# A change to a kernel

A Trainium2 kernel in raw Bass. Each change is traced through the code before it is run; then its result is given, and at the end why.

## The inputs

The reference program's inputs, by name, type and shape:

~~~text
L0_attn_x: float32 [16, 256, 128]
L0_attn_W1: float32 [128, 128]
L0_attn_b1: float32 [128]
L0_attn_W2: float32 [128, 128]
L0_attn_b2: float32 [128]
L0_attn_Wg: float32 [3072, 128]
L0_attn_bg: float32 [3072]
L0_attn_Wo: float32 [128, 1024]
L0_attn_bo: float32 [128]
L0_ffn_keys: float32 [16, 128]
L0_ffn_w1: float32 [16, 512, 128]
L0_ffn_b1: float32 [16, 512]
L0_ffn_w2: float32 [16, 128, 512]
L0_ffn_b2: float32 [16, 128]
L0_ffn_rw: float32 [16, 128]
L0_ffn_rb: float32 [16]
L1_attn_Wq: float32 [128, 128]
L1_attn_Wk: float32 [128, 128]
L1_attn_Wv: float32 [128, 128]
L1_attn_Wo: float32 [128, 128]
L1_attn_bo: float32 [128]
L1_attn_Aq: float32 [16, 128]
L1_attn_Bq: float32 [128, 16]
L1_attn_Ak: float32 [16, 128]
L1_attn_Bk: float32 [128, 16]
L1_attn_Av: float32 [16, 128]
L1_attn_Bv: float32 [128, 16]
L1_attn_Ao: float32 [16, 128]
L1_attn_Bo: float32 [128, 16]
L1_ffn_wf: float32 [128, 128]
L1_ffn_uf: float32 [128, 128]
L1_ffn_bf: float32 [128]
L1_ffn_wi: float32 [128, 128]
L1_ffn_ui: float32 [128, 128]
L1_ffn_bi: float32 [128]
L1_ffn_wc: float32 [128, 128]
L1_ffn_uc: float32 [128, 128]
L1_ffn_bc: float32 [128]
L1_ffn_wo: float32 [128, 128]
L1_ffn_uo: float32 [128, 128]
L1_ffn_bo: float32 [128]
L1_ffn_in_c: float32 [128]
~~~

## The kernel

This version passes the check below. Parts that the changes do not touch are left out, as marked.

~~~python
import concourse.bass as bass
from concourse import mybir
from contextlib import ExitStack
DT = mybir.dt
fp32, bf16, i32, u32 = DT.float32, DT.bfloat16, DT.int32, DT.uint32
ACT = mybir.ActivationFunctionType
ALU = mybir.AluOpType
B, N, D = 16, 256, 128
TOK = B * N
TT = N // 128
H, DH = 16, 64
PAIRS = H // 2
# ... lines 13 to 16 left out
H1, DH1 = 16, 8
SCALE1 = DH1 ** -0.5
RANK, LORA = 16, 1.0 / 16
NPART = 3
MROW = 64
NMAX = NPART * H // 2
# ... lines 23 to 40 left out
class Tally:
    FULL = 3
    def __init__(self, offsets):
        self.offsets = offsets
    def before(self, b, k=0):
        if not isinstance(b, int):
            n = len(self.offsets)
            return n * b + (self.before(self.FULL) - n * self.FULL + k)
        takes_place = [(c, n, any(0 <= c + o < B for o in offs)) for c in range(-3, b + 1) for n, offs in enumerate(self.offsets)]
        return sum(t for c, n, t in takes_place if (c, n) < (b, k))
# ... lines 51 to 74 left out
def build(nc, t, out):
    ctx = ExitStack()
    with ctx:
        def sb(name, shape, dt=fp32, c=ctx):
            return c.enter_context(nc.sbuf_tensor(name, shape, dt))
        def sem(name):
            return ctx.enter_context(nc.semaphore(name))
        psum = ctx.enter_context(nc.psum_tensor("psum", [128, 8 * 512], fp32))
        bank = [psum[:, i * 512:(i + 1) * 512] for i in range(8)]
        ident = sb("ident", [128, 128])
        x_all = sb("x_all", [128, B * TT, D])
# ... lines 86 to 166 left out
        cwqk = sb("cwqk", [128, 2, D])
# ... lines 168 to 171 left out
        gcol = sb("gcol", [128, 4])
# ... lines 173 to 176 left out
        qst = [sb("qst0", [128, H, N], bf16), sb("qst1", [128, H, N], bf16),
               spare[:, 2 * B * N:2 * B * N + H * N // 2].bitcast(bf16).rearrange("q (h n) -> q h n", h=H)]
        kst = [sb("kst0", [128, H, N], bf16), sb("kst1", [128, H, N], bf16),
               spare[:, 2 * B * N + H * N // 2:2 * B * N + H * N].bitcast(bf16).rearrange("q (h n) -> q h n", h=H)]
        shift = qst[0][:, :, :].rearrange("q h n -> q (h n)").bitcast(fp32).rearrange("q (n e) -> q n e", e=E)
        v32 = sb("v32", [128, 3, TT, H, 32])
        xo_all = spare[:, 0:B * N].rearrange("q (t d) -> q t d", d=D)
        pc = spare[:, B * N:2 * B * N].rearrange("q (s h j n) -> q s h j n", s=4, h=2, j=TT)
        c2 = sb("c2", [128, N])
# ... lines 186 to 197 left out
        acc, res2 = sums[:, 0:TT, :], sums[:, TT:2 * TT, :]
        x2c = sb("x2c", [128, TT, D])
        x2T = sb("x2T", [128, 3, N])
        parts = sb("parts", [128, NPART, 2 * N], bf16)
# ... lines 202 to 207 stand in the diff
        otok = sb("otok", [128, TT, D])
        oT = sb("oT", [128, N])
        x3c = sb("x3c", [128, TT, D])
        x3T = sb("x3T", [128, N])
        tf = sb("tf", [128, N])
        ti = sb("ti", [128, N])
        tg = sb("tg", [128, N])
# ... lines 215 to 223 left out
        TI, DN = [bank[4], bank[7]], [bank[5], bank[6]]
        S0, S1, PTA, PTB, OTB, J, Y, M = bank
# ... lines 226 to 228 left out
        plan_d = nc.dram_tensor("plan_d", (128, 4), i32, kind="Internal").ap()
        names = """w_in xT_in0 xT_in1 xT_in2 xT_in3 wg_in rest_in x_in wall_in cst cst2 went_on hA_mm hA_act hB_mm h_ready
            qk_mm q_ev k_ev v_mm v_ev hv_ready
            scores shifted_ready exps rinv_ready pn_ready pt_mm ptA_ev ptB_ev pv_mm ot_ev wo_mm yT_ev
# ... lines 233 to 239 stand in the diff
        def pair(b, p, off=0):
            return 8 * b + (p + off)
        def is_pair(b, p, off):
            return 0 <= 8 * b + p + off < 8 * B if isinstance(b, int) else True
        def is_batch(b, off):
            return 0 <= b + off < B if isinstance(b, int) else True
        def need(eng, name, n):
            if not isinstance(n, int) or n > 0:
                eng.wait_ge(s[name], n)
        def need_alone(eng, name, n):
            if not isinstance(n, int) or n > 0:
                eng.wait_ge(s[name], n)
                eng.sem_inc(s["went_on"], 1)
        GROUPS = B // 4
        def group(c):
            return [x[:, 8 * c:8 * c + 8, :].rearrange("q (k i) d -> q k i d", i=TT) for x in (xo_all, x_all)]
        def per_batch(v):
            return v[:, :, :].rearrange("q (o i) d -> q o i d", o=1).to_broadcast([128, 4, TT, D])
        def has(b, off):
# ... lines 259 to 277 stand in the diff
            return 0 <= 4 * i + p + off < NT if isinstance(i, int) else True
        def pad(eng, e):
            at = eng.value_load(pad_at[0:1, e:e + 1], min_val=0, max_val=DUMMY) if e < E else DUMMY
            eng.dma_start(xs[bass.ds(at, GT), :], zrow[:, :]).then_inc(s["pad_in"], 16)
# ... lines 282 to 284 left out
        def _(sp):
            def load(dst, src, signal):
                dst = dst[:, :, :] if len(dst.shape) == 3 else dst[:, :]
                sp.dma_start(dst, t[src]).then_inc(s[signal], 16)
            for dst, src in ((w1, "w1T"), (w2, "w2T"), (cols, "colsA")):
                load(dst, src, "w_in")
            for c in range(4):
                sp.dma_start(hT[:, c * (TOK // 4):(c + 1) * (TOK // 4)], t["xT"][:, c * (TOK // 4):(c + 1) * (TOK // 4)]).then_inc(s[f"xT_in{c}"], 16)
            load(wg, "wgT", "wg_in")
            for dst, src in ((ident, "ident"), (bv, "bvB"), (keysT, "keysT"), (rwT, "rwT"), (rconst, "rbB"), (wo, "woT")):
                load(dst, src, "rest_in")
            sp.dma_start(x_all[:, :, :], t["x"].rearrange("(n p) d -> p n d", p=128)).then_inc(s["x_in"], 16)
            load(wall[:, :, 0:WA + FC * D + 1], "wall", "wall_in")
            sp.wait_ge(s["plan_ready"], 1)
            sp.dma_start(plan_d, plan2[:, :, :].rearrange("q k c -> q (k c)")).then_inc(s["plan_out"], 16)
            sp.wait_ge(s["zrow_ready"], 1)
            for e in range(3):
                pad(sp, e)
            sp.wait_ge(s["plan_out"], 16)
            sp.dma_start(plan[:, :], plan_d.rearrange("(o t) c -> o (t c)", o=1)).then_inc(s["plan_in"], 16)
            for e in range(3, E // 2):
                pad(sp, e)
            sp.wait_ge(s["plan_in"], 16)
            sp.wait_ge(s["pad_in"], 16 * (E + 1))
            sp.wait_ge(s["a_done"], 4)
            def row_of(n):
                at = 2 * n + 1
                src = plan[0:1, at:at + 1] if isinstance(n, int) else plan[0:1, bass.ds(at, 1)]
                return sp.value_load(src, min_val=0, max_val=DUMMY)
            def load_rows(n, buf):
                need_alone(sp, "tin_mm", n - 3)
                sp.dma_start(xg[:, buf, :], xs[bass.ds(row_of(n), GT), :]).then_inc(s[f"xg_in{buf}"], 16)
            def store_rows(n, buf):
                need_alone(sp, "yrow_ready", n + 2)
                need_alone(sp, "ys_out", 8 * n)
                sp.dma_start(ys[bass.ds(n * GT, 2 * GT), :].rearrange("(a p) d -> p a d", a=2), yrow[:, buf:buf + 2, :]).then_inc(s["ys_out"], 16)
            for n in range(4):
                load_rows(n, n)
            def body(i):
# ... lines 324 to 329 left out
                if isinstance(i, int) and i == 0:
                    for dst, src in ((cw, "cw"), (lora_a, "lora_a"), (lora_b, "lora_b"), (gw, "gw"), (gu, "gu"), (gcol, "gcol"),
                                     (bo1, "bo1"), (bo2, "bo2")):
                        load(dst, src, "cw_in")
# ... lines 334 to 339 stand in the diff
                    need_alone(sp, "stk", 16 * NSTK * (b + 2))
                    for w in range(2):
                        sp.dma_start(qkd[w].rearrange("a r n -> r a n"), parts[:, :, w * N:(w + 1) * N]).then_inc(s["qkd_out"], 16)
                    need_alone(sp, "qkd_out", 32 * (b + 3))
                    need_alone(sp, "st_full", 8 * b)
                    rows = qkd.rearrange("w a (d h) n -> w (a d) h n", h=H1)
                    n = 0
                    for qa in range(NPART):
                        count = NPART - qa
                        sp.dma_start(kst[load][DH1 * n:DH1 * (n + count), :, :], rows[1, 0:DH1 * count, :, :]).then_inc(s["stk"], 16)
# ... lines 350 to 355 stand in the diff
                sp.wait_ge(s["fin_ready"], c + 1)
                sp.dma_start(out[c * 4 * N:(c + 1) * 4 * N, :].rearrange("(n p) d -> p n d", p=128), x_all[:, 8 * c:8 * c + 8, :]).then_inc(s["out_done"], 16)
            sp.wait_ge(s["out_done"], 16 * B // 4)
        @block.gpsimd
        def _(pool):
# ... lines 361 to 384 left out
            def body(b):
                for p in range(8):
                    if p == 3 and is_batch(b, 1):
                        need(pool, "v_mm", 4 * b + 4)
                        g.tensor_copy(hV[:, :], hT[:, bass.ds((b + 1) * N, N)]).then_inc(s["hv_ready"], 1)
                    if p == 4 and is_batch(b, -1):
                        need_alone(pool, "var_ready", b)
                        g.tensor_tensor(rstd[:, :], veps[:, :], minus_half[:, 0:TT], ALU.pow).then_inc(s["pow_ready"], 1)
                    if p == 5 and is_batch(b, -1):
                        need(pool, "x1c_ready", b)
                        g.tensor_copy(x_all[:, bass.ds((b - 1) * TT, TT), :], x1c[:, :, :]).then_inc(s["x1_kept"], 1)
                    if p < 4 and is_batch(b, -2):
                        if p == 0:
                            need_alone(pool, "pos_ready", b - 1)
# ... lines 399 to 402 left out
                    if is_pair(b, p, 0):
                        par = p % 2
                        for h in range(2):
                            need_alone(pool, "rinv_ready", 2 * pair(b, p) + (h + 1))
                            for it in range(TT):
                                n = 2 * h + it
                                x = P[:, par, it, h, 0:(N - WINDOW if it == 0 else N)]
                                g.tensor_scalar(x, x, rinv[:, par, n:n + 1], None, ALU.mult).then_inc(s["pn_ready"], 1)
            batch_loop(pool, 2, B - 1, 3, body)
            pool.wait_ge(s["scat"], 16 * B * TT * TOPK)
# ... lines 413 to 452 left out
            g.memset(v32[:, :, :, :, DH1:DH1 + 1], 1.0).then_inc(s["cleared"], 1)
# ... lines 454 to 456 left out
            g.drain().then_inc(s["cleared"], 1)
            pool.wait_ge(s["ys_out"], 8 * NT)
            def fetch(b):
                if has(b, 4):
                    g.tensor_copy(posc[:, :], pos_all[:, bass.ds((b + 4) * TT * TOPK, TT * TOPK)]).then_inc(s["posc_ready"], 1)
                    need_alone(pool, "posc_ready", b + 5)
                    need_alone(pool, "comb_done", b + 4)
                    for n in range(TT * TOPK):
                        g.indirect_dma_start(out=yk[:, n, :], out_offset=None, in_=ys,
                                             in_offset=bass.IndirectOffsetOnAxis(posc[:, n:n + 1], 0)).then_inc(s["yk_in"], 16)
            def keep(b):
                if has(b, 3) or has(b, -1):
                    n = TT * (has(b, 3) + has(b, -1))
                    need_alone(pool, "var2_ready", b + 4)
                    g.tensor_tensor(rstd2[:, 0, 0:n], ve2[:, 0, 0:n], minus_half[:, 0:n], ALU.pow).then_inc(s["pow2_ready"], 1)
                if has(b, -1):
                    need(pool, "x3_ready", b)
                    g.tensor_copy(x_all[:, bass.ds((b - 1) * TT, TT), :], x3c[:, :, :]).then_inc(s["x3_kept"], 1)
                if has(b, 3):
                    need_alone(pool, "x2_ready", b + 4)
                    g.tensor_tensor(x_all[:, bass.ds((b + 3) * TT, TT), :], x2c[:, :, :],
                                    bo1[:, :].rearrange("q (o d) -> q o d", o=1).to_broadcast([128, TT, D]), ALU.add).then_inc(s["x2_kept"], 1)
            def weigh(b):
                if has(b, 4):
                    need(pool, "yk_in", 16 * TT * TOPK * (b + 5))
                    g.tensor_copy(gcur[:, :], gate_all[:, bass.ds(b + 4, 1), :].rearrange("q o k -> q (o k)"))
                    g.drain()
                    g.tensor_tensor(yk[:, :, :], yk[:, :, :], gcur[:, :].rearrange("q (n o) -> q n o", o=1).to_broadcast([128, TT * TOPK, D]), ALU.mult)
# ... lines 485 to 490 left out
                    g.tensor_tensor(acc, acc, x_all[:, bass.ds((b + 4) * TT, TT), :], ALU.add).then_inc(s["comb_done"], 1)
            def clear_rows(b, slot):
                if has(b, 2):
                    need_alone(pool, "st_full", 8 * b)
# ... lines 495 to 512 stand in the diff
            g.tensor_tensor(xo, xo, per_batch(state), ALU.add).then_inc(s["h_pre_last"], 1)
            for c in range(GROUPS):
                if c == 1:
                    pool.wait_ge(s["h_act"], GROUPS)
# ... lines 517 to 520 left out
        def _(pe):
            mm = nc.tensor.matmul
            pe.wait_ge(s["w_in"], 48)
            def qk(b, p, n):
# ... lines 525 to 528 left out
                tok = hT[:, bass.ds(c * N, N)] if not isinstance(c, int) else hT[:, c * N:(c + 1) * N]
                mm(J[:, 0:N], wg[:, r * 128:(r + 1) * 128], tok, start=True, stop=True)
                mm(J[:, N:2 * N], wg[:, H * DH + r * 128:H * DH + (r + 1) * 128], tok, start=True, stop=True).then_inc(s["qk_mm"], 1)
            def vproj(nv, half, jt):
                need(pe, "v_ev", nv)
                c0 = 2 * H * DH + half * 512
                mm(M[:, :], hV[:, jt * 128:(jt + 1) * 128], wg[:, c0:c0 + 512], start=True, stop=True).then_inc(s["v_mm"], 1)
            for c in range(NCH + 1):
                if c < NCH:
# ... lines 538 to 541 left out
                    mm(bank[c % 2][:, :], w1[:, :], hT[:, c * 512:(c + 1) * 512], start=True, stop=True).then_inc(s["hA_mm"], 1)
                if c >= 1:
# ... lines 544 to 546 left out
                    mm(bank[2 + c % 2][:, :], w2[:, :], h1[:, (c - 1) % 2, :], start=True, stop=True).then_inc(s["hB_mm"], 1)
# ... lines 548 to 554 left out
            mm(M[:, 0:E], ones[:, :], ksq[:, :], start=True, stop=True).then_inc(s["ksq_ready"], 1)
# ... lines 556 to 560 left out
            def body(b):
                for p in range(8):
# ... lines 563 to 591 left out
                    if is_pair(b, p, -3):
# ... lines 593 to 596 left out
                        mm(Y[:, 0:N], wo[:, r, :], OT[:, par1, :], start=(r == 0), stop=(r == 7)).then_inc(s["wo_mm"], 1)
# ... lines 598 to 620 left out
            def after_attention(b, p):
# ... lines 622 to 634 left out
                if p == 7:
# ... lines 636 to 642 left out
                    mm(M[:, 2 * E:3 * E], onesb[:, :], mask[:, 1, :], start=False, stop=True).then_inc(s["m_r"], 1)
            batch_loop(pe, 2, B - 1, 2, body)
            pe.wait_ge(s["wall_in"], 16)
            for e in range(E):
                b2 = wall[:, e, WA + FC * D:WA + FC * D + 1].to_broadcast([128, D])
                mm(psum[:, e * D:(e + 1) * D], b2, ident[:, :], start=True, stop=True).then_inc(s["b2_mm"], 1)
            pe.drain().then_inc(s["a_done"], 1)
            pe.wait_ge(s["a_done"], 4)
            def rows_in(n, buf, loads):
                need(pe, f"xg_in{buf}", loads)
                need(pe, "xgT_ready", n - 1)
                nc.tensor.transpose(TI[buf % 2][:, 0:GT], xg[:, buf, :], ident[:, :]).then_inc(s["tin_mm"], 1)
            rows_in(0, 0, 16)
            rows_in(1, 1, 16)
            def tiles(i):
                if isinstance(i, int) and i == 1:
                    pe.wait_ge(s["cw_in"], 128)
                    pe.wait_ge(s["xgT_ready"], 6)
                    for k in range(4):
                        last = mm(MIS[1][:, k * D:(k + 1) * D], lora_a[:, k, :], lora_b[:, k, :], start=True, stop=True)
                    last.then_inc(s["lora_mm"], 1)
                for p in range(4):
                    n, two = 4 * i + p, p % 2
                    if is_tile(i, p, 0):
# ... lines 667 to 669 left out
                        for f in range(FC):
                            at = (f // 2) * 512 + (f % 2) * GT
                            mm(UP[two][:, at:at + GT], wA[:, p, f * 128:(f + 1) * 128], xgT[:, p, :], start=True, stop=True).then_inc(s["up_mm"], 1)
                    if isinstance(i, int) and i == 1 and p == 1:
                        pe.wait_ge(s["c_set"], 1)
                    if is_tile(i, p, 2):
                        rows_in(n + 2, (p + 2) % 4, 16 * (i + (p + 2) // 4) + 16)
                    if is_tile(i, p, -2):
# ... lines 678 to 681 left out
                        for f in range(FC):
                            last = mm(DN[two][:, 0:D], hid[:, m, f, :], wB[:, m, f * D:(f + 1) * D], start=(f == 0), stop=(f == FC - 1))
                        last.then_inc(s["dn_mm"], 1)
            batch_loop(pe, 2, NT // 4 - 1, 2, tiles)
            pe.wait_ge(s["c_set"], 1)
            pe.wait_ge(s["cleared"], 2)
            def attention(b, par):
                nxt = (par + 1) % 3
# ... lines 690 to 699 stand in the diff
                                last = mm(ST[:, (2 * k + jt) * N:(2 * k + jt + 1) * N], kst[par][:, 2 * p + k, jt * 128:(jt + 1) * 128],
                                          qst[par][:, 2 * p + k, :], start=True, stop=True)
                        last.then_inc(s["st_full"], 1)
                    off, j = quad(b, p)
# ... lines 704 to 709 stand in the diff
                                hd = 4 * j + r
                                last = mm(OB[32 * r:32 * r + 32, 0:N], v32[:, vpar, jt, hd, :], pc[:, hd // 2 % 4, r % 2, jt, :],
                                          start=(jt == 0), stop=(jt == TT - 1))
# ... lines 713 to 753 stand in the diff
                            need(pe, "x2_ready", b + 4)
                            for it in range(TT):
                                last = nc.tensor.transpose(shared(TX)[:, it * 128:(it + 1) * 128], x2c[:, it, :], ident[:, :])
                        if has(b, -1):
# ... lines 758 to 764 stand in the diff
                    return
                if p == 0:
                    need(pe, "rows_clear", b + 2)
                    need(pe, "stk", 16 * NSTK * (b + 2))
                for h in (2 * p, 2 * p + 1):
                    need(pe, "max_done", H1 * (b + 1) + (h - 2))
                    for it in range(TT):
                        last = mm(SB[(nxt + h) % 3][:, it * N:(it + 1) * N], qst[nxt][:, h, it * 128:(it + 1) * 128],
                                  kst[nxt][:, h, :], start=True, stop=True)
                    last.then_inc(s["s_full"], 1)
            def maxima_T(b, use, half, n):
                need_free(pe, b, use)
                need_alone(pe, "nm_ready", n)
                for it in range(TT):
                    last = nc.tensor.transpose(shared(use).bitcast(bf16)[0:NPART * H1 // 2, it * 128:(it + 1) * 128],
                                               nmx[:, it, half, :, :].rearrange("q a h -> q (a h)"), identb[:, :])
                last.then_inc(s[f"full{use[0]}"], 1)
            def gates(b, use):
                need_free(pe, b, use)
                for n, k in enumerate((0, 1) if use == GA else (2,)):
                    mm(shared(use)[:, n * N:(n + 1) * N], gw[:, k, :], x3T[:, :], start=True, stop=False)
                    last = mm(shared(use)[:, n * N:(n + 1) * N], gu[:, k, :], c2[:, :], start=False, stop=True)
                if use == GB:
                    for it in range(TT):
                        last = mm(shared(use)[:, N + it * D:N + (it + 1) * D], x3T[:, it * 128:(it + 1) * 128], gw[:, 3, :], start=True, stop=True)
                last.then_inc(s[f"full{use[0]}"], 1)
            attention_loop(pe, attention)
            pe.wait_ge(s["scan_done"], B + 1)
            for it in range(TT):
                last = mm(SB[0][:, it * D:(it + 1) * D], c2[:, it * 128:(it + 1) * 128], gu[:, 3, :], start=True, stop=True)
            last.then_inc(s["state_mm"], 1)
        @block.scalar
        def _(act):
            sc = nc.scalar
            act.wait_ge(s["w_in"], 48)
            def qk_evac(b, p, n):
                r = (p + 7) % 8
                need(act, "qk_mm", n + 1)
                sc.activation(qT[:, r, :], J[:, 0:N], ACT.Identity, bias=cols[:, 3 + r:4 + r]).then_inc(s["q_ev"], 1)
                sc.activation(kT[:, r, :], J[:, N:2 * N], ACT.Identity, bias=cols[:, 3 + PAIRS + r:4 + PAIRS + r]).then_inc(s["k_ev"], 1)
            for c in range(NCH + 1):
                if c < NCH:
# ... lines 807 to 809 left out
                    sc.activation(h1[:, c % 2, :], bank[c % 2][:, :], ACT.Silu, bias=cols[:, 0:1]).then_inc(s["hA_act"], 1)
                if c >= 1:
                    act.wait_ge(s["hB_mm"], c)
                    sc.activation(hT[:, (c - 1) * 512:c * 512], bank[2 + c % 2][:, :], ACT.Identity, bias=cols[:, 1:2]).then_inc(s["h_ready"], 1)
# ... lines 814 to 817 left out
            def body(b):
                for p in range(8):
# ... lines 820 to 825 left out
                    if is_pair(b, p, -2):
                        need(act, "pt_mm", 2 * pair(b, p, -1))
                        need(act, "pv_mm", pair(b, p, -3))
                        sc.activation(PT[:, par, 1, WINDOW:2 * N], PTB[:, WINDOW:2 * N], ACT.Copy).then_inc(s["ptB_ev"], 1)
                    if p == 5 and is_batch(b, -1):
                        need(act, "m_x", b)
                        sc.activation(x1T[:, :], M[:, 0:N], ACT.Copy).then_inc(s["x1T_ready"], 1)
                    if is_pair(b, p, 0):
                        need(act, "pt_mm", 2 * pair(b, p) - 2 if not isinstance(b, int) or 8 * b + p > 1 else 0)
                        for h in range(2):
                            for it in range(TT):
# ... lines 837 to 839 left out
                                last = sc.activation(P[:, par, it, h, 0:w], shifted[:, par, it, h, 0:w], ACT.Exp, scale=-1.0,
                                                     bias=least[:, par, n:n + 1], accum_out=rowsum[:, par, n:n + 1])
# ... lines 842 to 844 left out
                    if p == 5 and is_batch(b, -1):
                        for it in range(TT):
                            sc.activation(sqj[:, :], x1c[:, it, :], ACT.Square, accum_out=xsq[:, it:it + 1]).then_inc(s["xsq_ready"], 1)
                            need(act, "xsq_ready", 2 * b - 1 + it)
                    if is_pair(b, p, -2):
                        need(act, "pv_mm", pair(b, p, -1))
                        need(act, "wo_mm", pair(b, p, -3))
                        sc.activation(OT[:, par, :], OTB[:, 0:N], ACT.Copy).then_inc(s["ot_ev"], 1)
                    if p == 2 and is_batch(b, -1):
                        need(act, "wo_mm", 8 * b)
                        need(act, "m_y", b - 1)
                        sc.activation(yT[:, :], Y[:, 0:N], ACT.Identity, bias=cols[:, 2:3]).then_inc(s["yT_ev"], 1)
            batch_loop(act, 2, B - 1, 2, body)
            for k in range(0, E, 4):
                act.wait_ge(s["b2_mm"], k + 4)
                sc.copy(wall[:, k:k + 4, WA + FC * D:WCOLS], psum[:, k * D:(k + 4) * D].rearrange("q (e d) -> q e d", e=4))
# ... lines 861 to 866 left out
            def tiles(i):
                for p in range(4):
                    n, two = 4 * i + p, p % 2
                    if is_tile(i, p, 0):
                        need(act, "dn_mm", n - 3)
                        for f in range(FC):
                            at = (f // 2) * 512 + (f % 2) * GT
                            need(act, "up_mm", 4 * n + (2 * (f // 2) + 2))
                            sc.activation(hid[:, p, f, :], UP[two][:, at:at + GT], ACT.Gelu, bias=wA[:, p, F + f:F + f + 1]).then_inc(s["hid_ready"], 1)
            batch_loop(act, 2, NT // 4 - 1, 2, tiles)
            def attention(b, par):
                for p in range(8):
                    off, j = quad(b, p)
                    if has(b, 0):
                        need(act, "st_full", 8 * b + p + 1)
                        need(act, "pv_full", 4 * b + (p // 2 - 1))
# ... lines 883 to 903 stand in the diff
                        sc.activation(parts[:, 0, :], shared(QK)[:, :], ACT.Copy).then_inc(s["a1_ready"], 1)
# ... lines 905 to 930 stand in the diff
                    act.wait_ge(s["h_pre"], c + 1)
                else:
                    act.wait_ge(s["h_pre_last"], 1)
                sc.activation(xo_all[:, 8 * c:8 * c + 8, :], xo_all[:, 8 * c:8 * c + 8, :], ACT.Tanh).then_inc(s["h_act"], 1)
            for c in range(GROUPS):
                act.wait_ge(s["scale_ready"], c + 1)
                for k in range(8):
                    x = x_all[:, 8 * c + k, :]
                    last = sc.activation(x, x, ACT.Identity, scale=rstd2[:, c, k:k + 1], bias=shift2[:, c, k:k + 1])
                last.then_inc(s["fin_ready"], 1)
        @block.vector
        def _(dve):
            v = nc.vector
            dve.wait_ge(s["rest_in"], 96)
            v.tensor_tensor(ksq[:, :], keysT[:, :], keysT[:, :], ALU.mult)
            v.scalar_tensor_tensor(rmat[:, :], keysT[:, :], 2.0, rwT[:, :], ALU.mult, ALU.add)
            v.drain()
            dve.wait_ge(s["cst"], 9)
            v.tensor_scalar(first_row[:, :], first_row[:, :], 16.0, None, ALU.mult).then_inc(s["rmat_ready"], 1)
            dve.wait_ge(s["ksq_ready"], 1)
            v.tensor_tensor(rconst[:, :], rconst[:, :], M[:, 0:E], ALU.subtract).then_inc(s["rmat_ready"], 1)
# ... lines 952 to 955 left out
            def values(n, half, jt):
                need(dve, "v_mm", n)
                cs = slice(512 * half, 512 * half + 512)
                v.tensor_tensor(V[:, jt, cs], M[:, :], bv[:, cs], ALU.add).then_inc(s["v_ev"], 1)
            def body(b):
                for p in range(8):
# ... lines 962 to 966 left out
                    if is_pair(b, p, 0):
                        for h, bk in ((0, S0), (1, S1)):
                            need_alone(dve, "scores", 2 * pair(b, p) + (h + 1))
                            for it in range(TT):
# ... lines 971 to 973 left out
                                v.tensor_tensor_reduce(out=shifted[:, par, it, h, 0:w], in0=bk[:, c0:c0 + w],
                                                       in1=band[:, it, 0:w], scale=-SCALE0, scalar=3.0e38, op0=ALU.add, op1=ALU.min,
# ... lines 976 to 988 left out
                    if p == 6 and is_batch(b, -1):
# ... lines 990 to 992 left out
                        v.tensor_scalar(ntop[:, :], top[:, :, 0], -1.0, None, ALU.mult).then_inc(s["top_ready"], 1)
# ... lines 994 to 1091 left out
            v.tensor_tensor(delta[:, 1:E], past[:, 1:E], past[:, 0:E - 1], ALU.subtract).then_inc(s["plan_ready"], 1)
# ... lines 1093 to 1098 left out
            def weights_A(e, par):
                v.tensor_copy(wA[:, par, :], wall[:, bass.ds(e, 1), 0:WA].rearrange("q o c -> q (o c)")).then_inc(s["wA_ready"], 1)
            def weights_B(e, par):
                v.tensor_copy(wB[:, par, :], wall[:, bass.ds(e, 1), WA:WCOLS].rearrange("q o c -> q (o c)")).then_inc(s["wB_ready"], 1)
# ... lines 1103 to 1110 left out
            def add_lora():
                dve.wait_ge(s["cw_in"], 128)
                dve.wait_ge(s["lora_mm"], 1)
                for k in range(2):
                    v.scalar_tensor_tensor(cwqk[:, k, :].rearrange("q (d h) -> q h d", h=H1), MIS[1][:, k * D:(k + 1) * D].rearrange("q (h d) -> q h d", h=H1), LORA,
                                           cw[:, k, :].rearrange("q (h d) -> q h d", h=H1), ALU.mult, ALU.add)
                v.scalar_tensor_tensor(cw[:, 2:4, :], MIS[1][:, 2 * D:4 * D].rearrange("q (k d) -> q k d", k=2), LORA, cw[:, 2:4, :], ALU.mult, ALU.add)
                v.drain().then_inc(s["c_set"], 1)
            def prepare():
                v.tensor_copy(identb[:, :], ident[:, :])
                v.tensor_scalar(gu[:, :, :], gu[:, :, :], 0.5, None, ALU.mult)
                v.tensor_scalar(gcol[:, 0:2], gcol[:, 0:2], 0.5, None, ALU.mult)
                v.memset(c2[:, :], 0.0)
                v.drain()
                v.tensor_scalar(c2[:, :], c2[:, :], gcol[:, 3:4], 2.0, ALU.add, ALU.mult).then_inc(s["scan_done"], 1)
                npos = B * TT * TOPK
                v.tensor_tensor(shift[:, :, :], posf_all[:, :].rearrange("q (n o) -> q n o", o=1).to_broadcast([128, npos, E]),
                                first_row[:, :].rearrange("q (o e) -> q o e", o=1).to_broadcast([128, npos, E]), ALU.is_ge).then_inc(s["plan_ready"], 1)
            def tiles(i):
# ... lines 1130 to 1142 left out
                        need(dve, "ys_out", 16 * ((n - 4) // 2) if isinstance(n, int) else 32 * i + (16 * ((p - 4) // 2)))
                        v.tensor_tensor(yrow[:, m, :], DN[p % 2][:, 0:D], wB[:, m, FC * D:FC * D + D], ALU.add).then_inc(s["yrow_ready"], 1)
                    if is_tile(i, p, 2):
                        need(dve, "yrow_ready", n - 1)
                        weights_B(e, q)
# ... lines 1148 to 1159 stand in the diff
                for h in (2 * p, 2 * p + 1):
                    need(dve, "s_full", H1 * (b + 1) + (h + 1))
                    v.tensor_reduce(out=mx[:, :, h], in_=SB[(par + 1 + h) % 3].rearrange("q (i n) -> q i n", i=TT),
                                    axis=mybir.AxisListType.X, op=ALU.max).then_inc(s["max_done"], 1)
            def minus_maxima(half):
                m = mx[:, :, half * H1 // 2:(half + 1) * H1 // 2]
                n = [nmx[:, :, half, k, :] for k in range(NPART)]
                v.drain()
                v.tensor_scalar(n[0], m, -1.0, None, ALU.mult)
                v.drain()
                v.scalar_tensor_tensor(mrest[:, :, :], m, -1.0, n[0], ALU.mult, ALU.subtract)
# ... lines 1171 to 1173 left out
                v.tensor_tensor(n[2], mrest[:, :, :], n[1], ALU.subtract).then_inc(s["nm_ready"], 1)
            def norm_tiles(b):
                first = 0 if has(b, 3) else TT
                outs = [x2c[:, it, :] for it in range(TT)] if has(b, 3) else []
                return sums[:, first:, :], outs + ([x3c[:, it, :] for it in range(TT)] if has(b, -1) else [])
            def norms_start(b):
                if has(b, 3):
                    need(dve, "comb_done", b + 4)
# ... lines 1182 to 1188 stand in the diff
                moments(v, x, n, st2, mv2[:, 0], nh2[:, 0, 0:n], ve2[:, 0, 0:n]).then_inc(s["var2_ready"], 1)
            def norms_end(b):
                x, outs = norm_tiles(b)
                n = len(outs)
                need(dve, "pow2_ready", b + 4)
                refine(v, rstd2[:, 0, 0:n], nh2[:, 0, 0:n], u2[:, 0:n])
                if has(b, 3):
                    need(dve, "x2_kept", b + 3)
# ... lines 1197 to 1203 stand in the diff
                if has(b, -1):
                    done[-1].then_inc(s["x3_ready"], 1)
            def attention(b, par):
                for p in range(8):
                    if p == 0 and has(b, 0):
                        minus_maxima(1)
                    if p == 4 and has(b, 1):
# ... lines 1211 to 1242 stand in the diff
                xo, xt = group(c)
                v.tensor_tensor(xo, xo, per_batch(state), ALU.add).then_inc(s["h_pre"], 1)
            def squared(c):
                x, h = x_all[:, 8 * c:8 * c + 8, :], xo_all[:, 8 * c:8 * c + 8, :]
                if c < GROUPS - 1:
# ... lines 1248 to 1253 left out
            def scales(c):
                dve.wait_ge(s["pow3_ready"], c + 1)
                refine(v, rstd2[:, c, :], nh2[:, c, :], u2[:, :])
                v.scalar_tensor_tensor(shift2[:, c, :], mv2[:, c, :, 0], -1.0, rstd2[:, c, :], ALU.mult, ALU.mult).then_inc(s["scale_ready"], 1)
            dve.wait_ge(s["x3_kept"], B + 1)
# ... lines 1259 to 1263 left out
def laid_out(inputs):
# ... lines 1265 to 1283 left out
    r["ident"] = np.eye(128, dtype=np.float32)
# ... lines 1285 to 1309 left out
~~~

## The check

Each version is built for the chip and then run in the instruction-level simulator with its race detector on. The run must end, and the outputs must be finite and agree with the reference within bounds. A version can fail by a data race, a semaphore race, a deadlock, NaN or inf, wrong values, a read of memory that it has not written, or a refusal by the build. The simulator fills memory that was never written with NaN and refuses most reads of bytes that still belong to an earlier tile. The race detector takes semaphore waits and drains, with what follows from them, as order. Queue order serves between TensorE's matmuls and transposes, except in the row-tile case below; on another engine it does not order a compute instruction's write after an earlier compute instruction's read, whatever the distance. It also counts as data races, when nothing orders them, two engines on one PSUM bank and 32-partition quadrant, reads included; two matmuls from different row tiles of one tiling mode into one bank and quadrant; and two Pool instructions in which different Q7 cores both read or both write the same 16 partitions, the cores being counted from each operand's start partition. A wait on an engine's compute instruction covers its earlier compute instructions. Most reads of SBUF or PSUM bytes last written under another tensor's name are refused, padding included.

## Change 1, to the kernel above

~~~diff
--- before.py
+++ after.py
@@ -202,6 +202,7 @@
         rest = sb("rest", [128, 2 * N])
         mx = sb("mx", [128, TT, H])
         mrest = sb("mrest", [128, TT, H // 2])
+        mrow = sb("mrow", [NMAX, 2, N], bf16)
         nmx = sb("nmx", [128, TT, 2, NPART, H // 2], bf16)
         oTc = sb("oTc", [128, N])
         dinv = sb("dinv", [128, TT, 4])
@@ -233,7 +234,7 @@
             m_y var_ready pow_ready x1c_ready m_x x1T_ready m_l mask_ready m_r pos_ready xsq_ready x1_kept scat exp_w top_ready
             ksq_ready rmat_ready a_done plan_ready zrow_ready plan_out plan_in pad_in
             b2_mm xg_in0 xg_in1 xg_in2 xg_in3 tin_mm xgT_ready wA_ready wB_ready up_mm hid_ready dn_mm yrow_ready ys_out
-            cw_in lora_mm c_set cleared st_full exps1 s_full max_done pv_full o_free full0 full1 free0 free1 a1_ready parts_ready
+            cw_in lora_mm c_set cleared mrow_ready mrow_in to_full to_free st_full exps1 s_full max_done pv_full o_free full0 full1 free0 free1 a1_ready parts_ready
             qkd_out stk rows_clear nm_ready x2_ready x2_kept x3_ready x3_kept gate_act scan_done
             yk_in comb_done var2_ready pow2_ready posc_ready state_mm state_ready h_pre h_pre_last last_sum var3_ready pow3_ready scale_ready h_act fin_ready out_done""".split()
         s = {n: sem(n) for n in names}
@@ -259,19 +260,20 @@
             return 0 <= b + off < B if isinstance(b, int) else True
         PRODUCTS = [(0, 0), (0, 1), (0, 2), (1, 0), (1, 1), (2, 0)]
         NSTK = len(PRODUCTS) + NPART
-        TO3, TMB, QK, TOT, VP, TO0, WO = (1, 0), (0, 0), (0, 1), (1, 1), (0, 2), (1, 2), (0, 3)
-        GB, TMA, TO1, TX, GA, TO2 = (1, 3), (1, 4), (0, 5), (1, 5), (0, 4), (0, 6)
-        tally = [Tally([(0,), (2,), (1,), (-1,), (-2,), (0,), (0,)]), Tally([(-1,), (-1,), (0,), (-2,), (1,), (3, -1)])]
-        TOS = [TO3, TO0, TO1, TO2]
+        TMB, TOT, WO, GB, TX = (0, 0), (0, 1), (0, 2), (0, 3), (0, 4)
+        QK, VP, GA, TMA = (1, 0), (1, 1), (1, 2), (1, 3)
+        tally = [Tally([(0,), (-1,), (-1,), (-2,), (3, -1)]), Tally([(2,), (1,), (-2,), (1,)])]
         ST = psum[:, 0:1024]
         SB = [bank[2], bank[3], bank[4]]
-        OB, MIS = bank[5], [bank[6], bank[7]]
+        OB, TO, MIS = bank[5][:, 0:N], bank[5][:, N:2 * N], [bank[6], bank[7]]
         def shared(use):
             return MIS[use[0]]
         def need_full(eng, b, use):
             need(eng, f"full{use[0]}", tally[use[0]].before(b, use[1] + 1))
         def need_free(eng, b, use, done=0):
             need(eng, f"free{use[0]}", tally[use[0]].before(b, use[1] + done))
+        def need_x2T_x3T(eng, b):
+            need(eng, f"free{TX[0]}", tally[TX[0]].before(b))
         def quad(b, p):
             return (-1, 3) if p < 2 else (0, p // 2 - 1)
         def is_tile(i, p, off):
@@ -334,6 +336,8 @@
             batch_loop(sp, 2, NT // 4 - 1, 2, body)
             sp.wait_ge(s["ys_out"], 8 * NT)
             def attention(b, par):
+                if has(b, 0):
+                    spread_maxima(par, 1, 2 * b + 2)
                 if has(b, 2):
                     load = (par + 2) % 3
                     need_alone(sp, "parts_ready", b + 3)
@@ -350,6 +354,13 @@
                         for k in range(count):
                             sp.dma_start(qst[load][DH1 * (n + k):DH1 * (n + k + 1), :, :], rows[0, DH1 * qa:DH1 * (qa + 1), :, :]).then_inc(s["stk"], 16)
                         n += count
+                if has(b, 1):
+                    spread_maxima((par + 1) % 3, 0, 2 * b + 3)
+            def spread_maxima(slot, half, n):
+                need_alone(sp, "mrow_ready", n)
+                hh = H1 // 2
+                sp.dma_start(qst[slot][MROW:MROW + NMAX, half * hh:half * hh + hh, :],
+                             mrow[:, half, :].rearrange("q (o n) -> q o n", o=1).to_broadcast([NMAX, hh, N])).then_inc(s["mrow_in"], 16)
             sp.wait_ge(s["cleared"], 2)
             attention_loop(sp, attention)
             for c in range(B // 4):
@@ -495,18 +506,29 @@
                     g.drain()
                     g.memset(qst[slot][MROW:MROW + NMAX, :, :].rearrange("q h n -> q (h n)").bitcast(fp32), 0.0).then_inc(s["rows_clear"], 1)
                     g.drain()
+            def new_state(b):
+                if has(b, -2):
+                    need_alone(pool, "gate_act", b - 1)
+                    g.tensor_scalar(tf[:, :], tf[:, :], 1.0, 0.5, ALU.add, ALU.mult)
+                    g.tensor_scalar(ti[:, :], ti[:, :], 1.0, None, ALU.add)
+                    g.drain()
+                    g.tensor_tensor(c2[:, :], c2[:, :], tf[:, :], ALU.mult)
+                    g.tensor_tensor(tg[:, :], tg[:, :], ti[:, :], ALU.mult)
+                    g.drain()
+                    g.tensor_tensor(c2[:, :], c2[:, :], tg[:, :], ALU.add).then_inc(s["scan_done"], 1)
             def outputs(b, par):
                 fetch(b)
                 keep(b)
                 clear_rows(b, (par + 2) % 3)
                 weigh(b)
+                new_state(b)
             pool.sem_inc(s["x3_kept"], 1)
             for b in range(-4, 3):
                 outputs(b, b % 3)
             with pool.Fori(0, 3) as i:
                 for k in range(3):
                     outputs(3 * i + (3 + k), k)
-            for b in range(B - 4, B + 1):
+            for b in range(B - 4, B + 2):
                 outputs(b, b % 3)
             xo, xt = group(GROUPS - 1)
             pool.wait_ge(s["state_ready"], 1)
@@ -690,10 +712,7 @@
                 for p in range(8):
                     if has(b, 0):
                         if p % 4 == 0:
-                            if p == 0:
-                                need_free(pe, b - 1, TMA, 1)
-                            else:
-                                need_free(pe, b, TMB, 1)
+                            need(pe, "mrow_in", 16 * (2 * b + (1 + p // 4)))
                         need(pe, "exps1", 8 * b + p)
                         for k in range(2):
                             for jt in range(TT):
@@ -704,6 +723,7 @@
                     if p % 2 == 0 and has(b, off):
                         need(pe, "exps1", 8 * b + p)
                         need(pe, "o_free", 4 * b + (p // 2 - 1))
+                        need(pe, "to_free", 4 * b + (p // 2 - 1))
                         vpar = par if off == 0 else (par + 2) % 3
                         for jt in range(TT):
                             for r in range(4):
@@ -713,41 +733,40 @@
                         last.then_inc(s["pv_full"], 1)
                     if p == 4 and has(b, -2):
                         need(pe, "scan_done", b - 1)
-                        need_free(pe, b, TO3)
+                        need_x2T_x3T(pe, b)
                         gates(b, GA)
                         gates(b, GB)
                     if p == 5 and has(b, 1):
                         maxima_T(b, TMA, 0, 2 * b + 3)
                     if p % 2 == 1 and has(b, off):
-                        use = TOS[(p - 1) // 2]
-                        need_free(pe, b, use)
                         need(pe, "o_free", 4 * b + (p - 1) // 2)
                         for it in range(TT):
-                            last = nc.tensor.transpose(shared(use)[:, it * 128:(it + 1) * 128], oTc[:, it * 128:(it + 1) * 128], ident[:, :])
-                        last.then_inc(s[f"full{use[0]}"], 1)
+                            last = nc.tensor.transpose(TO[:, it * 128:(it + 1) * 128], oTc[:, it * 128:(it + 1) * 128], ident[:, :])
+                        last.then_inc(s["to_full"], 1)
                     if p == 1 and has(b, 0):
                         maxima_T(b, TMB, 1, 2 * b + 2)
                     if p == 1 and has(b, 2):
                         need_free(pe, b, QK)
-                        need_free(pe, b, TO3)
+                        need_x2T_x3T(pe, b)
                         mm(shared(QK)[:, 0:N], cwqk[:, 0, :], x2T[:, (par + 2) % 3, :], start=True, stop=True)
-                        mm(shared(QK)[:, N:2 * N], cwqk[:, 1, :], x2T[:, (par + 2) % 3, :], start=True, stop=True).then_inc(s["full0"], 1)
+                        mm(shared(QK)[:, N:2 * N], cwqk[:, 1, :], x2T[:, (par + 2) % 3, :], start=True, stop=True).then_inc(s[f"full{QK[0]}"], 1)
                     if p == 2 and has(b, -1):
                         need_free(pe, b, TOT)
+                        need(pe, "to_free", 4 * b)
                         for it in range(TT):
                             last = nc.tensor.transpose(shared(TOT)[:, it * 128:(it + 1) * 128], otok[:, it, :], ident[:, :])
-                        last.then_inc(s["full1"], 1)
+                        last.then_inc(s[f"full{TOT[0]}"], 1)
                     if p == 2 and has(b, 1):
                         need_free(pe, b, VP)
                         for jt in range(TT):
                             last = mm(shared(VP)[:, jt * D:(jt + 1) * D], x2T[:, nxt, jt * 128:(jt + 1) * 128], cw[:, 2, :], start=True, stop=True)
-                        last.then_inc(s["full0"], 1)
+                        last.then_inc(s[f"full{VP[0]}"], 1)
                     if p == 3 and has(b, -1):
                         need_free(pe, b, WO)
                         need_free(pe, b, TOT, 1)
                         for it in range(TT):
                             last = mm(shared(WO)[:, it * D:(it + 1) * D], oT[:, it * 128:(it + 1) * 128], cw[:, 3, :], start=True, stop=True)
-                        last.then_inc(s["full0"], 1)
+                        last.then_inc(s[f"full{WO[0]}"], 1)
                     if p == 5 and (has(b, 3) or has(b, -1)):
                         need_free(pe, b, TX)
                         if has(b, 3):
@@ -758,7 +777,7 @@
                             need(pe, "x3_ready", b)
                             for it in range(TT):
                                 last = nc.tensor.transpose(shared(TX)[:, N + it * 128:N + (it + 1) * 128], x3c[:, it, :], ident[:, :])
-                        last.then_inc(s["full1"], 1)
+                        last.then_inc(s[f"full{TX[0]}"], 1)
                     scores(b, p, nxt)
             def scores(b, p, nxt):
                 if not has(b, 1):
@@ -883,21 +902,18 @@
                         sc.activation(pc[:, p % 4, :, :, :].rearrange("q h j n -> q (h j n)"), ST, ACT.Exp, scale=SCALE1).then_inc(s["exps1"], 1)
                     if p % 2 == 0 and has(b, off):
                         need(act, "pv_full", 4 * b + p // 2)
-                        if p > 0 and (p > 2 or has(b, -1)):
-                            need_full(act, b, TOS[p // 2 - 1])
-                        if p == 0:
-                            need(act, "full0", tally[0].before(b))
-                        sc.activation(oTc[:, :], OB[:, 0:N], ACT.Copy).then_inc(s["o_free"], 1)
+                        need(act, "to_full", 4 * b + (p // 2 - 1))
+                        sc.activation(oTc[:, :], OB, ACT.Copy).then_inc(s["o_free"], 1)
                     if p == 2 and has(b, -1):
                         need_full(act, b, TOT)
-                        sc.activation(oT[:, :], shared(TOT)[:, 0:N], ACT.Copy).then_inc(s["free1"], 1)
+                        sc.activation(oT[:, :], shared(TOT)[:, 0:N], ACT.Copy).then_inc(s[f"free{TOT[0]}"], 1)
                     if p == 2 and has(b, 1):
                         need_full(act, b, VP)
                         for jt in range(TT):
                             last = sc.activation(v32[:, (par + 1) % 3, jt, :, 0:DH1], shared(VP)[:, jt * D:(jt + 1) * D].rearrange("q (h d) -> q h d", h=H1), ACT.Copy)
-                        last.then_inc(s["free0"], 1)
+                        last.then_inc(s[f"free{VP[0]}"], 1)
                     if p == 1 and has(b, 0):
-                        maxima_row(b, TMB, par, 1)
+                        maxima_row(b, TMB, 1)
                     if p == 1 and has(b, 2):
                         need_full(act, b, QK)
                         need(act, "qkd_out", 32 * (b + 2))
@@ -905,26 +921,24 @@
                     if p == 4 and has(b, -2):
                         need_full(act, b, GA)
                         sc.activation(tf[:, :], shared(GA)[:, 0:N], ACT.Tanh, bias=gcol[:, 0:1], scale=0.5)
-                        sc.activation(ti[:, :], shared(GA)[:, N:2 * N], ACT.Tanh, bias=gcol[:, 1:2], scale=0.5).then_inc(s["free0"], 1)
+                        sc.activation(ti[:, :], shared(GA)[:, N:2 * N], ACT.Tanh, bias=gcol[:, 1:2], scale=0.5).then_inc(s[f"free{GA[0]}"], 1)
                     if p == 4 and has(b, -2):
                         need_full(act, b, GB)
                         sc.activation(tg[:, :], shared(GB)[:, 0:N], ACT.Tanh, bias=gcol[:, 2:3]).then_inc(s["gate_act"], 1)
-                        sc.activation(xo_all[:, bass.ds((b - 2) * TT, TT), :].rearrange("q i d -> q (i d)"), shared(GB)[:, N:2 * N], ACT.Copy).then_inc(s["free1"], 1)
+                        sc.activation(xo_all[:, bass.ds((b - 2) * TT, TT), :].rearrange("q i d -> q (i d)"), shared(GB)[:, N:2 * N], ACT.Copy).then_inc(s[f"free{GB[0]}"], 1)
                     if p == 5 and has(b, 1):
-                        maxima_row(b, TMA, (par + 1) % 3, 0)
+                        maxima_row(b, TMA, 0)
                     if p == 5 and (has(b, 3) or has(b, -1)):
                         need_full(act, b, TX)
                         if has(b, 3):
                             last = sc.activation(x2T[:, par, :], shared(TX)[:, 0:N], ACT.Copy)
                         if has(b, -1):
                             last = sc.activation(x3T[:, :], shared(TX)[:, N:2 * N], ACT.Copy)
-                        last.then_inc(s["free1"], 1)
-            def maxima_row(b, use, slot, half):
+                        last.then_inc(s[f"free{TX[0]}"], 1)
+            def maxima_row(b, use, half):
                 need_full(act, b, use)
-                hh = H1 // 2
-                sc.activation(qst[slot][MROW:MROW + NMAX, half * hh:half * hh + hh, :],
-                              shared(use).bitcast(bf16)[0:NMAX, 0:N].rearrange("q (o n) -> q o n", o=1).to_broadcast([NMAX, hh, N]),
-                              ACT.Copy).then_inc(s[f"free{use[0]}"], 1)
+                sc.activation(mrow[:, half, :], shared(use).bitcast(bf16)[0:NMAX, 0:N], ACT.Copy).then_inc(s["mrow_ready"], 1)
+                sc.sem_inc(s[f"free{use[0]}"], 1)
             attention_loop(act, attention)
             for c in range(GROUPS):
                 if c < GROUPS - 1:
@@ -1148,12 +1162,6 @@
                 if isinstance(i, int) and i == 1:
                     prepare()
             batch_loop(dve, 2, NT // 4 - 1, 2, tiles)
-            def new_state(b):
-                need(dve, "gate_act", b - 1)
-                v.scalar_tensor_tensor(c2[:, :], tf[:, :], 1.0, c2[:, :], ALU.add, ALU.mult)
-                v.scalar_tensor_tensor(tg[:, :], ti[:, :], 1.0, tg[:, :], ALU.add, ALU.mult)
-                v.drain()
-                v.scalar_tensor_tensor(c2[:, :], c2[:, :], 0.5, tg[:, :], ALU.mult, ALU.add).then_inc(s["scan_done"], 1)
             def row_maxima(b, p, par):
                 if not has(b, 1):
                     return
@@ -1182,7 +1190,7 @@
                 if has(b, -1):
                     need_full(dve, b, WO)
                     need(dve, "x2_kept", b)
-                    v.tensor_tensor(res2, shared(WO)[:, 0:N].rearrange("q (i d) -> q i d", i=TT), x_all[:, bass.ds((b - 1) * TT, TT), :], ALU.add).then_inc(s["free0"], 1)
+                    v.tensor_tensor(res2, shared(WO)[:, 0:N].rearrange("q (i d) -> q i d", i=TT), x_all[:, bass.ds((b - 1) * TT, TT), :], ALU.add).then_inc(s[f"free{WO[0]}"], 1)
                     v.drain()
                 x, outs = norm_tiles(b)
                 n = len(outs)
@@ -1197,7 +1205,7 @@
                 if has(b, -1):
                     need(dve, "x3_kept", b)
                 else:
-                    need(dve, "full1", tally[1].before(b))
+                    need(dve, f"full{TX[0]}", tally[TX[0]].before(b))
                 done = [v.tensor_scalar(outs[k], x[:, k, :], mv2[:, 0, k, 0:1], rstd2[:, 0, k:k + 1], ALU.subtract, ALU.mult) for k in range(n)]
                 if has(b, 3):
                     done[TT - 1].then_inc(s["x2_ready"], 1)
@@ -1211,32 +1219,29 @@
                         minus_maxima(0)
                     off, j = quad(b, p)
                     if p % 2 == 1 and has(b, off):
-                        use = TOS[(p - 1) // 2]
-                        need_full(dve, b, use)
-                        o = shared(use)[:, 0:N].rearrange("q (i r c) -> q i r c", i=TT, r=4)
+                        need(dve, "to_full", 4 * b + (p - 1) // 2)
+                        o = TO.rearrange("q (i r c) -> q i r c", i=TT, r=4)
                         v.reciprocal(dinv[:, :, :], o[:, :, :, DH1])
                         v.drain()
                         for it in range(TT):
                             last = v.tensor_tensor(otok[:, it, 32 * j:32 * j + 32].rearrange("q (r c) -> q r c", r=4), o[:, it, :, 0:DH1],
                                                    dinv[:, it, :].rearrange("q (r o) -> q r o", o=1).to_broadcast([128, 4, DH1]), ALU.mult)
-                        v.drain().then_inc(s[f"free{use[0]}"], 1)
+                        v.drain().then_inc(s["to_free"], 1)
                     if p == 3 and (has(b, 3) or has(b, -1)):
                         norms_start(b)
                     if p == 4 and (has(b, 3) or has(b, -1)):
                         norms_end(b)
-                    if p == 6 and has(b, -2):
-                        new_state(b)
                     row_maxima(b, p, par)
                     if p == 1 and has(b, 2):
                         need(dve, "a1_ready", b + 3)
-                        v.tensor_tensor(rest[:, :], shared(QK)[:, :], parts[:, 0, :], ALU.subtract).then_inc(s["free0"], 1)
+                        v.tensor_tensor(rest[:, :], shared(QK)[:, :], parts[:, 0, :], ALU.subtract).then_inc(s[f"free{QK[0]}"], 1)
                         v.drain()
                         v.tensor_copy(parts[:, 1, :], rest[:, :])
                         v.drain()
                         v.tensor_tensor(parts[:, 2, :], rest[:, :], parts[:, 1, :], ALU.subtract).then_inc(s["parts_ready"], 1)
             attention_loop(dve, attention)
             dve.wait_ge(s["state_mm"], 1)
-            need(dve, "free1", tally[1].before(B + 2))
+            need(dve, f"free{GB[0]}", tally[GB[0]].before(B + 2))
             v.tensor_tensor(state[:, :, :], SB[0][:, 0:N].rearrange("q (i d) -> q i d", i=TT), bo2[:, :].rearrange("q (o d) -> q o d", o=1).to_broadcast([128, TT, D]), ALU.add)
             v.drain().then_inc(s["state_ready"], 1)
             for c in range(GROUPS - 1):
~~~

### Trace

1. Hunks in order.
- `mrow` [24, 2, 256] bf16 is added, 1 KiB per partition.
- Semaphores `mrow_ready mrow_in to_full to_free` are added.
- Uses of banks 6 and 7 are renumbered. `OB` and `TO` become the two halves of bank 5. `need_x2T_x3T` is new.
- SP gains `spread_maxima`, a DMA from `mrow` to rows 64..87 of `qst`.
- Pool gains `new_state` and one more call of `outputs`.
- PE: ST waits on `mrow_in`, PV also on `to_free`, transposes go to `TO`, and `full` names follow the banks.
- ACT: `oTc` evacuation waits on `to_full`. `maxima_row` writes `mrow`, then does `sc.sem_inc(s[f"free{use[0]}"], 1)`.
- DVE loses `new_state`, reads `TO`, and increments `to_free`.

2. Do the tallies match PE order? In bank 6, PE issues TMB at p=1 (off 0), TOT p=2 (-1), WO p=3 (-1), GB p=4 (-2), TX p=5 (3 or -1), as in the first Tally. In bank 7 it issues QK p=1 (2), VP p=2 (1), GA p=4 (-2), TMA p=5 (1), as in the second. TX adds one increment for either offset, and `any(...)` counts one. Closed by `tally = [Tally([(0,), (-1,), (-1,), (-2,), (3, -1)]), ...]`.

3. Bank 5 now holds two buffers, so can two engines meet there? PV number at (b,p) is 4b+p/2: b=0, p=2 gives 1, and b=1, p=0 gives 4. PV n waits for `o_free` n-1 and `to_free` n-1. ACT reads `OB` after `pv_full` n. `TO` n at odd p waits for `o_free` 4b+(p-1)/2 = n, and DVE waits for `to_full` n. DVE's release is `v.drain().then_inc(s["to_free"], 1)`, behind its reads. All accesses form one chain. PV's `start` clears bits, not data, as the Trainium skill's PSUM page says, and no group is open across the switch. `oTc` is rewritten only after `to_full` n-1. TOT waits for `to_free` 4b, the count after DVE's p=1, so `otok` is complete. Closed.

4. Do `mrow` counts fit? Batch b=-1 gives half 0 for batch 0 as number 1; b=0, p=1 gives half 1 as 2; b=0, p=5 gives number 3. SP waits for 2b+2 and 2b+3. ST waits for 16*(2b+1) at p=0 and 16*(2b+2) at p=4. Could two DMAs share the semaphore in flight? Number 2b+2 needs `maxima_T` at p=1, behind PE's wait for 16*(2b+1) at p=0. Number 2b+3 needs p=5, behind the p=4 wait. One is in flight at a time. Rewriting `mrow[:, half]` is ordered by the same waits, through `need_full`.

5. `qst` rows: half 0 of slot b+1 is written after p=5 of b, while scores p=5..7 read heads 10..15, so the heads are disjoint. Half 1 of slot b is heads 8..15, and ST reads those from p=4, after its wait. `clear_rows` comes after `st_full` 8b, which is behind the matmuls that waited for the DMA. The DMA operand is SBUF to SBUF, its partitions come from dim 0, and its repeated source is legal. Closed.

6. Does SP stall PE? SP at b sends half 1 (PE p=1), stacks for b+2 (`parts_ready` from p=1, `st_full` 8b), then half 0 for b+1 (PE p=5). PE's p=4 wait needs only the first. At p=0 of b+1 both stacks and half 0 precede in SP order. No cycle.

7. `new_state` on Pool: first trip b=2 waits for `gate_act` 1, and `scan_done` goes 1 to 2. Last trip b=17 gives 17 = B+1, as PE awaits; the loop end `B + 2` supplies it. Values: c2*(tf+1)/2 + tg*(ti+1), equal to the old form. Drains stand between dependent writes and reads, and all operands are SBUF at partition 0. ACT's next write of `tf` follows GA, which waits for `scan_done` b-1. Pool's `c2` write follows `gate_act`, behind GA's and GB's matmuls. Does Pool block itself? `new_state(b)` needs PE's p=4, which needs `scan_done` from `new_state(b-1)`, and DVE's `pow2_ready` comes from `keep(b)`, before `new_state(b)`. No cycle.

8. `x2T` and `x3T` are guarded by `free0` up to `before(b)`, which includes TX of b-1. That increment rides on the last copy. TX(b) overwrites slot par after VP of b-1. DVE's changed wait `full{TX[0]}` is bank 6, consistent.

9. The release of a maxima bank: the old activation carried `.then_inc(s[f"free{use[0]}"], 1)`. Now the activation carries `mrow_ready`, and a separate `sc.sem_inc` gives the free count. Does it mark the activation's read as finished? On the Trainium skill's PSUM page, sem ops are sequencer-only, and the sequencer waits for earlier instructions to be dispatched, not completed. An increment on a trailing instruction of that class is by itself no completion signal; a wait or an explicit drain is needed before it. None stands between the activation and `sc.sem_inc`.

10. Does something else order PE's next write? For TMA (bank 7) it comes in the next batch, with QK at p=1 at the earliest, after the `mrow_in` wait at p=0, whose DMA followed `mrow_ready` on the activation. Closed. For TMB (bank 6), at b=0 the next write is TX at p=5, after the p=4 `mrow_in` wait; closed. At b=1 it is TOT at p=2, before that wait. There PE holds `exps1` 8b+2 = 10, the exp of p=1, issued by ACT before `maxima_row`; `o_free` 4b, from ACT's p=0; `to_free` 4b from DVE; and `free0` from the bare increment. None follows from the activation's completion.

11. So at b=1 ACT may still read partitions 0..23 of bank 6 while TOT's transpose writes it on all partitions. Against this, the check says a wait on an engine's compute instruction covers its earlier compute instructions. If the standalone `sem_inc` counts as such an instruction, the pair is ordered. Printed uses of `sem_inc` do not settle this: `went_on` and `x3_kept` release no data, while completions elsewhere use `drain().then_inc`.

12. Weighing: counts, slots, values and queues close. One access remains, the ACT read of bank 6 against TOT's transpose from b=1, released only by `sc.sem_inc(s[f"free{use[0]}"], 1)`. By the skill's rule this is an unordered PSUM access pair, so a data race is the likeliest first failure. A pass remains possible if the detector counts the increment as covering the activation.

Verdict before the run: it fails with a data race (chance of passing: 45 in 100).

### Result

The version failed with a data race.

~~~text
PsumBankConflict: PSUM bank conflict (core 0): PE WRITE(psum) and the earlier Activation READ(psum) both use PSUM bank 6, partitions 0-31, and nothing orders them: the earlier instruction is Activation instruction #1754 and engine PE is only synchronized with Activation instructions through #1753.
Prior Instruction I-7256 : ACT Activation wait:S[full0]>=6 out=[dt.bfloat16@mrow_set+256:[[512, 24], [1, 256]]] in=[dt.bfloat16@psum_set+6144:[[8192, 24], [1, 256]], 0, 1, 0] func=ActivationFunctionType.Copy  update:S[mrow_ready]++1
Current Instruction I-4142 :  PE Matmult wait:S[to_free]>=4 out=[dt.float32@psum_set+3072:[[4096, 128], [1, 128]]] in=[dt.float32@ident_set:[[128, 128], [1, 128]], dt.float32@otok_set:[[256, 128], [1, 128]]] start_tensor_calc=True stop_tensor_calc=True is_transpose=True tile_size=(128, 128) tile_position=(0, 0) 
~~~

## Trying a fix

Steps 9 to 11 found it. ACT #1754 is the `maxima_row` activation updating `mrow_ready`. I-4142 is TOT's transpose, waiting on `to_free` 4 at b=1. Its `free0` count must follow completion of the bank 6 read; a drain carrying that increment supplies this for both maxima banks.

~~~diff
--- before.py
+++ after.py
@@ -939,5 +939,5 @@
                 need_full(act, b, use)
                 sc.activation(mrow[:, half, :], shared(use).bitcast(bf16)[0:NMAX, 0:N], ACT.Copy).then_inc(s["mrow_ready"], 1)
-                sc.sem_inc(s[f"free{use[0]}"], 1)
+                sc.drain().then_inc(s[f"free{use[0]}"], 1)
             attention_loop(act, attention)
             for c in range(GROUPS):
~~~

The drain comes after the activation and finishes only when its read is done, so PE's `free0` or `free1` wait now orders the next bank write. Counts stay the same, and no memory or new wait is added, so no cycle arises. The risk is a second fault behind the first, in the `mrow` DMA, the shared bank 5 or Pool's `new_state`; the trace's counts for these hold, so a pass is likely. Chance of passing: 85 in 100.

The patched version passed the check.

The pass confirms that a drain carrying the `free` increment orders the bank's next writer after the maxima read; the patched version was not run on a chip. It cures the fault and keeps the whole change. The same line also serves TMA, whose next bank write step 10 had already found ordered through `mrow_in`.

## Why change 1 failed

The deciding rule is on the Trainium skill's PSUM page: an increment on a sequencer-only instruction can fire while the engine instruction is in flight, so it belongs on the producer or on a drain. Before the change the activation that read the bank carried its `free` increment itself. By the skill page a chip is exposed too: a collision, or a maxima row overwritten before it is read. That was not run.

The trace in hindsight. Step 9 decided the case by taking `sc.sem_inc` as no completion signal, and step 10 followed it to the pair that the message names. The counts in step 10 hold when recounted.

Step 11 left open whether the standalone increment covers the activation. The result settles that for this checker: it does not. The check found no second fault in the patched version, which agrees with the closures in steps 3 to 8.

To carry over. When a change moves an instruction's one completion increment to another semaphore and adds a bare `sem_inc` for the first, find every wait on the first semaphore. For each one, check in every trip, the first and last included, whether what it releases is still ordered after the instruction's completion, by an increment on that instruction or, for a compute instruction, on a later compute instruction of its engine or on a drain behind it, directly or through a chain of waits.
